# A change to a kernel

A Trainium2 kernel in raw Bass. Each change is traced through the code before it is run; then its result is given, and at the end why.

## The inputs

The reference program's inputs, by name, type and shape:

~~~text
x: float32 [2, 1024, 256]
ctx_1024: float32 [2, 64, 256]
mask_Bx1x1xS2_ff0: float32 [2, 1, 1, 64]
L0_attn_fwd_norm: float32 [256]
L0_attn_fwd_inproj: float32 [1024, 256]
L0_attn_fwd_convw: float32 [512, 4]
L0_attn_fwd_convb: float32 [512]
L0_attn_fwd_xproj: float32 [96, 512]
L0_attn_fwd_dtw: float32 [512, 64]
L0_attn_fwd_dtb: float32 [512]
L0_attn_fwd_Alog: float32 [512, 16]
L0_attn_fwd_Dp: float32 [512]
L0_attn_fwd_outproj: float32 [256, 512]
L0_attn_bwd_norm: float32 [256]
L0_attn_bwd_inproj: float32 [1024, 256]
L0_attn_bwd_convw: float32 [512, 4]
L0_attn_bwd_convb: float32 [512]
L0_attn_bwd_xproj: float32 [96, 512]
L0_attn_bwd_dtw: float32 [512, 64]
L0_attn_bwd_dtb: float32 [512]
L0_attn_bwd_Alog: float32 [512, 16]
L0_attn_bwd_Dp: float32 [512]
L0_attn_bwd_outproj: float32 [256, 512]
L0_attn_normf: float32 [256]
L0_xattn_Wq: float32 [256, 256]
L0_xattn_Wk: float32 [256, 256]
L0_xattn_Wv: float32 [256, 256]
L0_xattn_Wo: float32 [256, 256]
L0_ffn_ln1_g: float32 [256]
L0_ffn_ln1_b: float32 [256]
L0_ffn_ln2_g: float32 [256]
L0_ffn_ln2_b: float32 [256]
L0_ffn_w_qkv: float32 [256, 768]
L0_ffn_w_o: float32 [256, 256]
L0_ffn_w_gate: float32 [256, 8]
L0_ffn_w1: float32 [8, 256, 1024]
L0_ffn_b1: float32 [8, 1024]
L0_ffn_w2: float32 [8, 1024, 256]
L0_ffn_b2: float32 [8, 256]
L1_attn_norm_w: float32 [256]
L1_attn_in_proj_w: float32 [1024, 256]
L1_attn_conv_w: float32 [512, 1, 4]
L1_attn_conv_b: float32 [512]
L1_attn_x_proj_w: float32 [48, 512]
L1_attn_dt_proj_w: float32 [512, 16]
L1_attn_dt_proj_b: float32 [512]
L1_attn_A_log: float32 [512, 16]
L1_attn_D: float32 [512]
L1_attn_out_proj_w: float32 [256, 512]
L1_xattn_Wq: float32 [256, 256]
L1_xattn_bq: float32 [256]
L1_xattn_Wk: float32 [256, 256]
L1_xattn_bk: float32 [256]
L1_xattn_Wv: float32 [256, 256]
L1_xattn_bv: float32 [256]
L1_xattn_Wo: float32 [256, 256]
L1_xattn_bo: float32 [256]
L1_ffn_cn_w1: float32 [256, 256]
L1_ffn_cn_b1: float32 [256]
L1_ffn_cn_w2: float32 [256, 128]
L1_ffn_cn_b2: float32 [128]
L1_ffn_cn_w3: float32 [128, 64]
L1_ffn_cn_b3: float32 [64]
L1_ffn_cn_w4: float32 [64, 1]
L1_ffn_cn_b4: float32 [1]
L1_ffn_gc_w1: float32 [256, 128]
L1_ffn_gc_b1: float32 [128]
L1_ffn_gc_w2: float32 [128, 64]
L1_ffn_gc_b2: float32 [64]
L1_ffn_gc_w3: float32 [64, 1]
L1_ffn_gc_b3: float32 [1]
L1_ffn_adaptive_range: float32 [1]
~~~

## The kernel

This version passes the check below. Parts that the changes do not touch are left out, as marked.

~~~python
from contextlib import ExitStack
import concourse.bass as bass
from concourse import mybir
F32 = mybir.dt.float32
BF16 = mybir.dt.bfloat16
ACT = mybir.ActivationFunctionType
ALU = mybir.AluOpType
AX = mybir.AxisListType
P = 128
B, S, D = 2, 1024, 256
T = B * S
KD = D // P
CH = 512
NCH = T // CH
BCH = S // CH
EI = 512
EB = EI // P
NS = 16
# ... lines 19 to 21 left out
EPS = 1e-5
class Core:
    def __init__(self, nc, ctx, dram):
        self.nc, self.ctx, self.dram = nc, ctx, dram
# ... lines 26 to 29 left out
class Scope:
    def __init__(self, core):
        self.core, self.stack = core, ExitStack()
# ... lines 33 to 40 left out
        core = self.core
# ... lines 42 to 45 left out
        for sem in self.sems:
            core.nc.gpsimd.sem_clear(sem)
        core.cleared += self.sems
    def sb(self, name, shape, dt=F32):
        return self.stack.enter_context(self.core.nc.sbuf_tensor(self.tag + name, shape, dt))
    def psum(self, name, shape, dt=F32):
        return self.stack.enter_context(self.core.nc.psum_tensor(self.tag + name, shape, dt))
    def sem(self, name):
        self.sems.append(self.core.nc.alloc_semaphore(self.tag + name))
        return self.sems[-1]
# ... lines 56 to 62 left out
def start(core, consts):
    nc = core.nc
    with core.scope() as s:
        ident, ones = consts["ident"], consts["ones"]
# ... lines 67 to 87 left out
def norm(core, consts, src, dst, center, weight=None, bias=None, add_to=None, prefetch=()):
    with core.scope() as s:
        psum = s.psum("stat", [P, 2 * NCH, CH])
# ... lines 91 to 160 left out
        def _(act):
# ... lines 162 to 166 left out
            for c in range(NCH):
                act.wait_ge(var_ready, c + 1)
                act.activation(rstd[:, c, :], psum[:, c + NCH, :], ACT.Ln, bias=consts["eps"][:, 0:1])\
                   .then_inc(log_ready, 1)
            for c in range(NCH):
                act.wait_ge(log_ready, c + 1)
# ... lines 173 to 179 stand in the diff
    return units - lent(units)
def mixers(core, consts, xn, res, x, runs, post, source=None):
    dram = core.dram
    CHUNKS = [(r, b, c) for r in range(len(runs)) for b in range(B) for c in range(BCH)]
    NC = len(CHUNKS)
    PER_RUN = B * BCH
    steps = runs[0][2]
    with core.scope() as s:
        w_in = s.sb("w_in", [P, KD, 2 * EI])
        w_x = s.sb("w_x", [P, EB, XD])
        w_dt = s.sb("w_dt", [steps, EI])
        w_out = s.sb("w_out", [P, EB, D])
        taps = s.sb("taps", [P, EB * TAPS, P])
        cols = [s.sb(f"cols{r}", [P, 3, EB]) for r in range(len(runs))]
        a_neg = [s.sb(f"a_neg{r}", [P, EB * NS]) for r in range(len(runs))]
        in_x_loaded, in_z_loaded, x_loaded, dt_loaded, out_loaded, taps_loaded, small_loaded = (
            s.sem("in_x_loaded"), s.sem("in_z_loaded"), s.sem("x_loaded"), s.sem("dt_loaded"), s.sem("out_loaded"),
# ... lines 197 to 203 stand in the diff
        relu = pad[:, :, 0:CH]
        bc = s.sb("bc", [P, 2 * NS, CH])
        dbu = s.sb("dbu", [P, TERMS, CH])
        hc = s.sb("hc", [P, PRODUCTS, CH])
        y = [dx[:, p, 0:KD, :] for p in range(2)]
# ... lines 209 to 215 stand in the diff
        squares = [dx[:, 1, KD * j:KD * j + KD, :] for j in range(2)]
        ln_rstd = [gate[:, j, :] for j in range(2)]
        rms_rstd = [gate[:, KD + j, :] for j in range(2)]
        source_loaded = [s.sem(f"source_loaded{c}") for c in range(NCH)]
        ln_mean, ln_centered, ln_squared, ln_var = (s.sem("ln_mean"), s.sem("ln_centered"), s.sem("ln_squared"),
                                                    s.sem("ln_var"))
        ln_log, rms_log, ln_rstd_ready, rms_rstd_ready = (s.sem("ln_log"), s.sem("rms_log"), s.sem("ln_rstd_ready"),
                                                          s.sem("rms_rstd_ready"))
        xn_ready, res_ready = s.sem("xn_ready"), s.sem("res_ready")
        work_ready = [s.sem("work_ready0"), s.sem("work_ready1")]
        work_free = [s.sem("work_free0"), s.sem("work_free1")]
        a_ready, x_scaled, z_scaled, front = s.sem("a_ready"), s.sem("x_scaled"), s.sem("z_scaled"), s.sem("front")
        u_ready, gate_ready, soft_step, soft_ready = (s.sem("u_ready"), s.sem("gate_ready"), s.sem("soft_step"),
                                                      s.sem("soft_ready"))
        dt_ready, dx_ready, stored = s.sem("dt_ready"), s.sem("dx_ready"), s.sem("stored")
# ... lines 231 to 267 stand in the diff
            r, b, c = CHUNKS[g]
            if not runs[r][3]:
                return t[:, k, (b * BCH + c) * CH:(b * BCH + c + 1) * CH]
# ... lines 271 to 273 left out
        def _(sp):
            def reload(w, tile_part, key, loaded):
                sp.wait_ge(work_ready[w % 2], w // 2 + 1)
                sp.dma_start(tile_part, key).then_inc(loaded, 16)
            def store_rows(g):
                w = tile["rows", g, 0]
                sp.wait_ge(work_free[w % 2], w // 2 + 1)
# ... lines 281 to 288 left out
            sp.dma_start(w_in[:, :, 0:EI], dram[f"{first}_in"][:, :, 0:EI]).then_inc(in_x_loaded, 16)
            sp.dma_start(taps[:], dram[f"{first}_taps"]).then_inc(taps_loaded, 16)
            for r, run in enumerate(runs):
                sp.dma_start(cols[r][:], dram[f"{run[0]}_cols"]).then_inc(small_loaded, 16)
                sp.dma_start(a_neg[r][:], dram[f"{run[0]}_alog"]).then_inc(small_loaded, 16)
            sp.dma_start(w_x[:], dram[f"{first}_x"]).then_inc(x_loaded, 16)
            sp.dma_start(w_dt[:], dram[f"{first}_dt"]).then_inc(dt_loaded, 16)
            sp.dma_start(w_in[:, :, EI:2 * EI], dram[f"{first}_in"][:, :, EI:2 * EI]).then_inc(in_z_loaded, 16)
            sp.dma_start(w_out[:], dram[f"{first}_out"]).then_inc(out_loaded, 16)
            store_rows(0)
            for n in range(0, NS, 2):
                spread(0, n)
            for g in range(NC):
                if g + 2 < NC and (g + 2) % PER_RUN == 0:
                    name = runs[CHUNKS[g + 2][0]][0]
# ... lines 304 to 316 stand in the diff
                if g + 1 < NC:
                    for n in range(0, NS, 2):
                        sp.wait_ge(product_ready, own((g + 1) * UNITS - NS + n + 2))
                        spread(g + 1, n)
        @block.tensor
        def _(pe):
            def mean(c):
                if source is not None:
# ... lines 325 to 347 left out
            def conv(g, m, j):
                w, source = tile["conv", g, m], tile["x", g, m]
# ... lines 350 to 356 left out
            def in_z(g, m, k):
                w = tile["gate", g, m]
                if k == 0:
                    pe.wait_ge(z_scaled, KD * (CHUNKS[g][0] + 1))
                    pe.wait_ge(work_free[w % 2], w // 2)
                mm = pe.matmul(bank(w), w_in[:, k, EI + m * P:EI + (m + 1) * P], tokens(xn, k, g),
                               start=(k == 0), stop=(k == KD - 1))
                if k == KD - 1:
                    mm.then_inc(work_ready[w % 2], 1)
            def rows(g, k):
                w = tile["rows", g, 0]
                if k == 0:
                    pe.wait_ge(x_loaded, 16 * (CHUNKS[g][0] + 1))
                    if g:
                        pe.wait_ge(u_ready, g)
                    else:
                        for source in (tile["conv", 0, EB - 2], tile["conv", 0, EB - 1]):
                            pe.wait_ge(work_free[source % 2], source // 2 + 1)
                    pe.wait_ge(work_free[w % 2], w // 2)
                mm = pe.matmul(bank(w)[0:XD], w_x[:, k, :], u[:, g % 2, k, :], start=(k == 0), stop=(k == EB - 1))
                if k == EB - 1:
                    mm.then_inc(work_ready[w % 2], 1)
            def steps_of(g, m):
                w, source = tile["dt", g, m], tile["rows", g, 0]
                if m == 0:
                    pe.wait_ge(dt_loaded, 16 * (CHUNKS[g][0] + 1))
                    pe.wait_ge(work_free[source % 2], source // 2 + 1)
                pe.wait_ge(work_free[w % 2], w // 2)
                pe.matmul(bank(w), w_dt[:, m * P:(m + 1) * P], xd[0:steps, :], start=True, stop=True)\
                  .then_inc(work_ready[w % 2], 1)
            def total(g, i):
# ... lines 388 to 402 stand in the diff
                    pe.wait_ge(out_loaded, 16 * (CHUNKS[g][0] + 1))
                    pe.wait_ge(y_ready, EB * (g + 1))
                    pe.wait_ge(work_free[w % 2], w // 2)
                mm = pe.matmul(bank(w), w_out[:, k, m * P:(m + 1) * P], dx[:, g % 2, k, :], start=(k == 0), stop=(k == EB - 1))
                if k == EB - 1:
                    mm.then_inc(work_ready[w % 2], 1)
            def var(g, k):
                w = tile["var", g, 0]
                if k == 0:
                    pe.wait_ge(squared, g + 1)
                    pe.wait_ge(work_free[w % 2], w // 2)
                mm = pe.matmul(bank(w), consts["ones"][:], square[g % 2][:, k, :], start=(k == 0), stop=(k == KD - 1))
                if k == KD - 1:
                    mm.then_inc(work_ready[w % 2], 1)
# ... lines 417 to 423 left out
            for m in range(EB):
                for j in range(TAPS):
                    conv(0, m, j)
            variance(1)
            mean(3)
            for k in range(EB):
                rows(0, k)
            for m in range(EB):
                steps_of(0, m)
# ... lines 433 to 438 stand in the diff
                for i in range(UNITS):
# ... lines 440 to 457 stand in the diff
            if post is not None:
                for k in range(KD):
                    var(NC - 1, k)
        @block.vector
        def _(dve):
            def scan(g, i):
                unit = g * UNITS + i
                begin = 0.0 if CHUNKS[g][2] == 0 else state[:, i:i + 1]
                if CHUNKS[g][2] and i == 0:
                    dve.wait_ge(kept, (g + 1) // 2 * (UNITS // 2))
                    dve.wait_ge(kept_lent, (g + 1) // 2 * sum(LENT))
# ... lines 469 to 477 stand in the diff
                dve.wait_ge(scanned, unit + 1)
                at = unit % SCANS
                if LENT[i - 1]:
                    dve.tensor_copy(state[:, i:i + 1], psum[:, at, CH - 1:CH]).then_inc(kept, 1)
                else:
                    dve.tensor_copy(state[:, i - 1:i + 1].unsqueeze(2), psum[:, at - 1:at + 1, CH - 1:CH]).then_inc(kept, 1)
            def weigh(unit):
                n = unit % NS
                dve.wait_ge(scanned, unit + 1)
                if unit % UNITS < NS:
                    dve.wait_ge(row_loaded[n // 2], 16 * (unit // UNITS + 1))
                if unit >= PRODUCTS:
# ... lines 490 to 501 stand in the diff
                                  ALU.subtract).then_inc(ln_centered, 1)
            def scale_xn(c):
                dve.wait_ge(rms_rstd_ready, c + 1)
                dve.tensor_tensor(xn[:, :, at(c)], res[:, :, at(c)],
                                  rms_rstd[c % 2].unsqueeze(1).to_broadcast([P, KD, CH]), ALU.mult).then_inc(xn_ready, 1)
            def add_res(g, m):
                if m == 0 and g < NCH:
                    dve.wait_ge(res_ready, KD * (g + 1))
                for other in (tile["out", g, 0], tile["out", g, 1]):
                    dve.wait_ge(work_ready[other % 2], other // 2 + 1)
                w = tile["out", g, m]
                dve.tensor_tensor(y[g % 2][:, m, :], bank(w), tokens(res, m, g), ALU.add).then_inc(work_free[w % 2], 1)
            def scale_y(g, m):
                dve.wait_ge(rstd_ready, g + 1)
                dve.scalar_tensor_tensor(out=y[g % 2][:, m, :], in0=y[g % 2][:, m, :], scalar=post[:, m:m + 1], in1=rstd[g % 2],
                                         op0=ALU.mult, op1=ALU.mult).then_inc(normed, 1)
            center(0)
            center(1)
            scale_xn(0)
# ... lines 521 to 531 stand in the diff
                    unit = g * UNITS + i
                    if g == 0 and i in (4, 8):
                        scale_xn(KD + i // 4 - 1)
                    scan(g, i)
                    if CHUNKS[g][2] + 1 < BCH and i % 2:
# ... lines 537 to 554 stand in the diff
                for m in range(KD):
                    scale_y(NC - 1, m)
        @block.scalar
        def _(act):
# ... lines 559 to 563 left out
            def rms_of(c):
# ... lines 565 to 567 left out
                act.activation(rms_rstd[c % 2], stat(c, 1), ACT.Ln, bias=consts["eps"][:, 1:2], scale=1.0 + EPS)\
# ... lines 569 to 571 left out
            def ln_of(c):
                if c >= 2:
                    act.wait_ge(res_ready, KD * (c - 1))
                act.activation(ln_rstd[c % 2], stat(c, 1), ACT.Ln, bias=consts["eps"][:, 0:1]).then_inc(ln_log, 1)
                act.wait_ge(ln_log, c + 1)
                act.activation(ln_rstd[c % 2], ln_rstd[c % 2], ACT.Exp, scale=-0.5).then_inc(ln_rstd_ready, 1)
            def silu_conv(m):
                w = tile["conv", 0, m]
                act.wait_ge(work_ready[w % 2], w // 2 + 1)
                act.activation(u[:, 0, m, :], bank(w), ACT.Silu, bias=cols[0][:, 0, m:m + 1])\
                   .then_inc(work_free[w % 2], 1)
            def store_x(g, m):
                w = tile["x", g, m]
                if m == 0:
                    act.wait_ge(front, g + 1)
                act.wait_ge(work_ready[w % 2], w // 2 + 1)
                act.activation(pad[:, m, TAPS - 1:TAPS - 1 + CH], bank(w), ACT.Copy).then_inc(work_free[w % 2], 1)
# ... lines 589 to 595 stand in the diff
            def silu_u(g):
                for w in (tile["conv", g, EB - 2], tile["conv", g, EB - 1]):
                    act.wait_ge(work_free[w % 2], w // 2 + 1)
# ... lines 599 to 610 stand in the diff
                w = tile["rows", g, 0]
                if g:
                    act.wait_ge(stored, 16 * g)
                act.wait_ge(work_ready[w % 2], w // 2 + 1)
                act.activation(xd[:], bank(w)[0:XD], ACT.Copy).then_inc(work_free[w % 2], 1)
# ... lines 616 to 631 stand in the diff
                act.activation(square[g % 2], y[g % 2], ACT.Square).then_inc(squared, 1)
            def log_var(g):
                w = tile["var", g, 0]
                act.wait_ge(work_ready[w % 2], w // 2 + 1)
                act.activation(rstd[g % 2], bank(w), ACT.Ln, bias=consts["eps"][:, 0:1]).then_inc(work_free[w % 2], 1)
            def exp_var(g):
                w = tile["var", g, 0]
                act.wait_ge(work_free[w % 2], w // 2 + 1)
                act.activation(rstd[g % 2], rstd[g % 2], ACT.Exp, scale=-0.5).then_inc(rstd_ready, 1)
            def decay(g, i):
                unit = g * UNITS + i
                if i % NS == 0:
                    act.wait_ge(dt_ready, unit // NS + 1)
                if unit >= SCANS and LENT[(unit - SCANS) % UNITS]:
# ... lines 646 to 652 stand in the diff
            square_x(1)
            rms_of(0)
            ln_of(0)
            square_x(2)
            act.wait_ge(small_loaded, 32 * len(runs))
            for r in range(len(runs)):
                act.activation(a_neg[r][:], a_neg[r][:], ACT.Exp).then_inc(a_ready, 1)
            for r in range(len(runs)):
                act.wait_ge(a_ready, len(runs) + r)
                act.activation(a_neg[r][:], a_neg[r][:], ACT.Copy, scale=-1.0).then_inc(a_ready, 1)
# ... lines 663 to 671 left out
            for m in range(EB):
                store_steps(0, m)
# ... lines 674 to 677 left out
            act.wait_ge(a_ready, 2 * len(runs))
            for g in range(NC):
                for i in range(UNITS):
                    decay(g, i)
                    if g == 0 and i == 5:
                        rms_of(3)
# ... lines 684 to 711 stand in the diff
                square_y(NC - 1)
                log_var(NC - 1)
                exp_var(NC - 1)
        @block.gpsimd
        def _(pool):
            def scale_in(r, z, k):
                half = w_in[:, k, z * EI:(z + 1) * EI]
                pool.wait_ge((in_x_loaded, in_z_loaded)[z], 16 * (r + 1))
                pool.tensor_scalar(half, half, runs[r][1][:, k:k + 1], None, ALU.mult)\
                    .then_inc((x_scaled, z_scaled)[z], 1)
            def scale_res(c):
                pool.wait_ge(xn_ready, c + 1)
                pool.wait_ge(ln_rstd_ready, c + 1)
                for k in range(KD):
                    pool.tensor_tensor(res[:, k, at(c)], res[:, k, at(c)], ln_rstd[c % 2], ALU.mult).then_inc(res_ready, 1)
            def begin_pad(g):
                if g:
                    pool.wait_ge(dt_ready, EB * g)
                if CHUNKS[g][2] == 0:
                    pool.memset(pad[:, :, 0:TAPS - 1], 0.0).then_inc(front, 1)
# ... lines 732 to 739 stand in the diff
                elif g >= 2 and post is not None:
                    pool.wait_ge(normed, KD * (g - 1))
                elif g >= 2:
# ... lines 743 to 753 stand in the diff
                else:
                    w = tile["out", g, m]
                    pool.wait_ge(work_free[w % 2], w // 2 + 1)
                pool.tensor_tensor(tokens(x, m, g), tokens(x, m, g), y[g % 2][:, m, :], ALU.add).then_inc(x_added, 1)
            def term(g, i):
                unit = g * UNITS + i
                n = i % NS
                if n == 0:
                    pool.wait_ge(dx_ready, unit // NS + 1)
                if i < NS:
                    pool.wait_ge(row_loaded[n // 2], 16 * (g + 1))
                if unit >= TERMS:
                    pool.wait_ge(scanned, unit - TERMS + 1)
                pool.tensor_tensor(dbu[:, unit % TERMS, :], dx[:, g % 2, i // NS, :], bc[:, 2 * n, :], ALU.mult)\
                    .then_inc(dbu_ready, 1)
            def weigh_lent(unit):
                i = unit % UNITS
                pool.wait_ge(scanned, unit + 1)
# ... lines 772 to 784 stand in the diff
            for g in range(NC):
                for i in range(UNITS):
                    if g == 0 and i in (12, 18):
                        scale_res(KD + (i - 12) // 6)
# ... lines 789 to 812 stand in the diff
HD = D // H
SK = 64
QT = S // P
HB = P // HD
PAIRS = H // 2
def cross_attention(core, consts, name, x, causal):
    dram = core.dram
    with core.scope() as s:
        w = s.sb("w", [P, 4, KD, D])
        bias = s.sb("bias", [P, 3, KD])
# ... lines 823 to 842 left out
        SC, GB = 0, 4
# ... lines 844 to 896 left out
        def _(pe):
# ... lines 898 to 926 left out
            def var(c):
                if c < 2:
                    pe.wait_ge(squared, c + 1)
                    for k in range(KD):
                        mm = pe.matmul(stat_bank(c, 1), consts["ones"][:], square[:, c % 2, k, :],
                                       start=(k == 0), stop=(k == KD - 1))
                else:
                    pe.wait_ge(centered, c + 1)
                    pe.wait_ge(square_paired, c - 1)
                    mm = pe.matmul(stat_bank(c, 1), consts["ones"][:], pair[:, 1, :], start=True, stop=True)
                mm.then_inc(var_ready, 1)
# ... lines 938 to 950 left out
            def rows(c, i):
                b, n = c // BCH, c * TILES + i
                if i == 0:
                    pe.wait_ge(q_stored, KD * (c + 1))
                if n == 0:
                    pe.wait_ge(kd_ready, B * KD)
                    pe.wait_ge(k_stored, KD)
                    pe.wait_ge(vd_ready, B)
                if i < 2 and c:
                    pe.wait_ge(probs_ready, 4 * (c - 1) + 3 + i)
                if i >= 2:
                    pe.wait_ge(maxed, n - 1)
                late_here = causal and c % BCH == 0 and i == 0
                for hb in range(KD):
                    bank = banks[:, SC + 2 * (i % 2) + hb, :]
                    mm = pe.matmul(bank, q[:, hb, n * P:(n + 1) * P], kd[:, b, hb, :, :],
                                   start=True, stop=causal and not late_here)
                    if late_here:
                        pe.wait_ge(mask_ready, 1)
                        mm = pe.matmul(bank, consts["identb"][:], late[:, 0:SK].unsqueeze(1).to_broadcast([P, HB, SK]),
                                       start=False, stop=True)
                    if not causal:
                        if n == 0:
                            pe.wait_ge(mask_stored, 3 * 16)
                            pe.wait_ge(made, 3)
                        mm = pe.matmul(bank, ones3[:], maskb[:, b, :].unsqueeze(1).to_broadcast([3, HB, SK]),
                                       start=False, stop=True)
                mm.then_inc(scored, 1)
# ... lines 979 to 1034 left out
            def out(c):
                if c == 0:
                    pe.wait_ge(o_loaded, 16)
                pe.wait_ge(o_ready, KD * (c + 1))
                if c + 2 < NCH:
                    pe.wait_ge(q_stored, KD * (c + 3))
                for m in range(KD):
                    for k in range(KD):
                        mm = pe.matmul(banks[:, GB + m, :], w[:, 3, k, m * P:(m + 1) * P], o[:, c % 2, k, :],
                                       start=(k == 0), stop=(k == KD - 1))
                    mm.then_inc(out_ready, 1)
# ... lines 1046 to 1072 left out
        def _(dve):
# ... lines 1074 to 1078 left out
            def scale(c):
# ... lines 1080 to 1238 left out
        def _(pool):
# ... lines 1240 to 1256 left out
            def scale(c):
# ... lines 1258 to 1279 left out
WEIGHT_BANKS = (2, 3, 7)
E = 8
F = 1024
FB = F // P
def self_attention(core, consts, x, h, res, lns, zero):
    dram = core.dram
    with core.scope() as s:
# ... lines 1287 to 1331 left out
        UNITS = [(t, 0) for t in range(4)] + [(t, 1) for t in range(QT)]
# ... lines 1333 to 1395 left out
        def _(pe):
# ... lines 1397 to 1439 left out
            def max_tile(q, k):
# ... lines 1441 to 1451 left out
                bank = banks[:, i % 2, :]
# ... lines 1453 to 1466 left out
            def weight_tile(q, u, j):
# ... lines 1468 to 1480 left out
                bank = banks[:, WEIGHT_BANKS[i % len(WEIGHT_BANKS)], :]
# ... lines 1482 to 1543 left out
            for t in range(B * QT):
                bank = banks[:, t // 2 % 4, :]
# ... lines 1546 to 1670 left out
        def _(act):
# ... lines 1672 to 1676 left out
            def rstd_of(c):
# ... lines 1678 to 1680 left out
                act.activation(rstd[:, c % 2, 0, :], banks[:, VARS[c], :], ACT.Ln, bias=consts["eps"][:, 1:2],
                               scale=1.0 + EPS).then_inc(h_log, 1)
# ... lines 1683 to 1690 left out
            def split_qk(c, m):
# ... lines 1692 to 1695 left out
                act.activation(parts[:, c % 2, 0, m, :], banks[:, QK_BANKS[c][m], :], ACT.Copy,
                               scale=HD ** -0.5 if m < KD else 1.0).then_inc(split, 1)
# ... lines 1698 to 1788 left out
def experts(core, consts, h, res, x, xs_d, blank):
    dram = core.dram
    with core.scope() as s:
        NT = B * QT
        w_gate = s.sb("w_gate", [P, KD, E])
        b2 = s.sb("b2", [E, D])
        before = s.sb("before", [P, E, E])
# ... lines 1796 to 1802 left out
        shifted, prob, rank, kept, gate, picked, mask, count = (small[:, n] for n in range(8))
# ... lines 1804 to 1813 left out
        place = s.sb("place", [P, 2, NT], mybir.dt.int32)
# ... lines 1815 to 1834 left out
        loaded, step, exp_done, logits_ready = s.sem("loaded"), s.sem("step"), s.sem("exp_done"), s.sem("logits_ready")
        turned_ready, ht_ready = s.sem("turned_ready"), s.sem("ht_ready")
        mask_ready, counted, gate_ready, flat_ready, gate_stored = (
# ... lines 1838 to 1847 left out
        bias_ready, half_ready, y_ready, y_turned, added = (s.sem("bias_ready"), s.sem("half_ready"), s.sem("y_ready"),
# ... lines 1849 to 1883 left out
        def _(pe):
# ... lines 1885 to 1950 left out
            def bias(t2):
# ... lines 1952 to 2068 left out
        def _(act):
# ... lines 2070 to 2082 left out
            for b in range(NB):
                for f in range(FB):
# ... lines 2085 to 2088 left out
                    act.activation(hidden[:, b % 2, f, :], up[:, f, :], ACT.Gelu_apprx_tanh,
                                   bias=w1[:, b % 2, KD * F + f:KD * F + f + 1]).then_inc(hidden_ready, 1)
# ... lines 2091 to 2111 left out
def coupling(core, consts, r, x, out):
    dram = core.dram
    CYCLES = 3
    with core.scope() as s:
# ... lines 2116 to 2136 left out
        psum = s.psum("psum", [P, 8, CH])
        loaded, made, step = s.sem("loaded"), s.sem("made"), s.sem("step")
# ... lines 2139 to 2255 left out
        def _(dve):
            count = [1]
# ... lines 2258 to 2289 left out
def cols(a, n):
    return a.reshape(n, P).T
def rows(a):
    return a.reshape(-1, P, a.shape[-1]).transpose(1, 0, 2)
# ... lines 2294 to 2373 left out
def program(nc, dram, out, stages=range(6)):
    with ExitStack() as ctx:
        core = Core(nc, ctx, dram)
        def sb(name, shape, dt=F32):
            return ctx.enter_context(nc.sbuf_tensor(name, shape, dt))
        x = sb("x", [P, KD, T])
        consts = {"ident": sb("ident", [P, P]), "ones": sb("ones", [P, P]),
                  "eps": sb("eps", [P, 2]), "one": sb("one", [P, 1]), "norms": sb("norms", [P, 4, KD]), "identb": sb("identb", [P, P], BF16),
                  "head_mask": sb("head_mask", [P, HB]),
                  "pair_mask": sb("pair_mask", [P, 2])}
# ... lines 2384 to 2424 left out
    dram = {k: nc.dram_tensor(f"in_{k}", v.shape, mybir.dt.from_np(v.dtype), kind="ExternalInput").ap()
            for k, v in arrays.items()}
# ... lines 2427 to 2431 left out
~~~

## The check

Each version is built for the chip and then run in the instruction-level simulator with its race detector on. The run must end, and the outputs must be finite and agree with the reference within bounds. A version can fail by a data race, a semaphore race, a deadlock, NaN or inf, wrong values, a read of memory that it has not written, or a refusal by the build. The simulator fills memory that was never written with NaN and refuses most reads of bytes that still belong to an earlier tile.

## Change 1, to the kernel above

~~~diff
--- before.py
+++ after.py
@@ -173,7 +173,8 @@
                 act.activation(rstd[:, c, :], rstd[:, c, :], ACT.Exp, scale=-0.5).then_inc(rstd_ready, 1)
 UNITS = EB * NS
 SCANS, TERMS, PRODUCTS = 4, 3, 4
-LENT = [i < 3 * NS and i % 4 == 2 for i in range(UNITS)]
+LENT = [i < 3 * NS and i % NS in (2, 6, 8, 12, 14) for i in range(UNITS)]
+GATED, STEPS = 12, 6
 def lent(units):
     return units // UNITS * sum(LENT) + sum(LENT[:units % UNITS])
 def own(units):
@@ -197,7 +198,7 @@
             s.sem("taps_loaded"), s.sem("small_loaded"))
         first = runs[0][0]
         u = s.sb("u", [P, 2, EB, CH])
-        dt = s.sb("dt", [P, 2, EB, CH])
+        dt = s.sb("dt", [P, STEPS, CH])
         dx = s.sb("dx", [P, 2, EB, CH])
         gate = s.sb("gate", [P, EB, CH])
         pad = s.sb("pad", [P, EB, CH + TAPS - 1])
@@ -209,7 +210,8 @@
         square = [dx[:, p, KD:2 * KD, :] for p in range(2)]
         rstd = [dx[:, p, KD, :] for p in range(2)]
         xd = s.sb("xd", [XD, CH])
-        hs = s.sb("hs", [P, CH])
+        hs = s.sb("hs", [P, 2, CH])
+        skip_in = s.sb("skip_in", [P, EB, P])
         state = s.sb("state", [P, UNITS])
         psum = s.psum("psum", [P, 8, CH])
         rows_d = core.nc.dram_tensor(f"{first}_rows", (2, 2 * NS, CH), F32, kind="Internal").ap()
@@ -231,37 +233,47 @@
         row_loaded = [s.sem(f"row_loaded{n}") for n in range(NS // 2)]
         decay_ready, dbu_ready, scanned, kept = (s.sem("decay_ready"), s.sem("dbu_ready"), s.sem("scanned"),
                                                  s.sem("kept"))
-        product_ready, product_used, y_read, y_ready = (s.sem("product_ready"), s.sem("product_used"),
-                                                        s.sem("y_read"), s.sem("y_ready"))
+        product_ready, product_used, skip_made, y_ready = (s.sem("product_ready"), s.sem("product_used"),
+                                                           s.sem("skip_made"), s.sem("y_ready"))
         product_lent, kept_lent = s.sem("product_lent"), s.sem("kept_lent")
         squared, rstd_ready, normed, x_added = (s.sem("squared"), s.sem("rstd_ready"), s.sem("normed"),
                                                 s.sem("x_added"))
         block = s.block()
         tile = {}
-        def place(kind, g, count):
-            for m in range(count):
+        def place(kind, g, which):
+            for m in which:
                 tile[kind, g, m] = len(tile)
-        for kind, count in (("x", EB), ("conv", EB), ("rows", 1), ("dt", EB)):
-            place(kind, 0, count)
-        place("x", 1, EB)
+        for kind, count in (("x", EB), ("conv", EB), ("rows", 1), ("dt", EB), ("gate", EB)):
+            place(kind, 0, range(count))
+        place("x", 1, range(EB))
         for g in range(NC + 1):
             if g + 1 < NC:
-                place("conv", g + 1, EB)
+                place("conv", g + 1, range(EB))
+            if 0 < g < NC:
+                place("gate", g, (EB - 1,))
             if g:
-                place("out", g - 1, KD)
+                place("out", g - 1, range(KD))
             if g + 1 < NC:
-                place("rows", g + 1, 1)
-                place("dt", g + 1, EB)
+                place("rows", g + 1, (0,))
+                place("gate", g + 1, (0,))
+                place("dt", g + 1, range(EB))
             if g and post is not None:
-                place("var", g - 1, 1)
-            if g < NC:
-                place("gate", g, EB)
+                place("var", g - 1, (0,))
+            if g + 1 < NC:
+                place("gate", g + 1, (1,))
             if g + 2 < NC:
-                place("x", g + 2, EB)
+                place("x", g + 2, range(EB))
+            if g + 1 < NC:
+                place("gate", g + 1, (2,))
         def bank(w):
             return psum[:, SCANS + 2 + w % 2, :]
         def at(c):
             return slice(c * CH, (c + 1) * CH)
+        def step(g, e):
+            return dt[:, (g * EB + e) % STEPS, :]
+        def steps2(g, half):
+            first_of = (g * EB + 2 * half) % STEPS
+            return dt[:, first_of:first_of + 2, :]
         def stat(c, var):
             return psum[:, SCANS + c % 2 if var else c, :]
         def tokens(t, k, g):
@@ -304,13 +316,14 @@
                     reload(tile["x", g + 1, EB - 1], w_in[:, :, 0:EI], dram[f"{name}_in"][:, :, 0:EI], in_x_loaded)
                     reload(tile["conv", g + 1, EB - 1], taps[:], dram[f"{name}_taps"], taps_loaded)
                     reload(tile["rows", g + 1, 0], w_x[:], dram[f"{name}_x"], x_loaded)
+                if g + 1 < NC and (g + 1) % PER_RUN == 0:
+                    name = runs[CHUNKS[g + 1][0]][0]
+                    reload(tile["gate", g, EB - 1], w_in[:, :, EI:2 * EI], dram[f"{name}_in"][:, :, EI:2 * EI], in_z_loaded)
                 if g + 1 < NC:
                     store_rows(g + 1)
                 if g + 2 < NC and (g + 2) % PER_RUN == 0:
+                    name = runs[CHUNKS[g + 2][0]][0]
                     reload(tile["dt", g + 1, EB - 1], w_dt[:], dram[f"{name}_dt"], dt_loaded)
-                if g + 1 < NC and (g + 1) % PER_RUN == 0:
-                    name = runs[CHUNKS[g + 1][0]][0]
-                    reload(tile["gate", g, EB - 1], w_in[:, :, EI:2 * EI], dram[f"{name}_in"][:, :, EI:2 * EI], in_z_loaded)
                 if g and g % PER_RUN == 0:
                     name = runs[CHUNKS[g][0]][0]
                     reload(tile["out", g - 1, KD - 1], w_out[:], dram[f"{name}_out"], out_loaded)
@@ -388,15 +401,20 @@
                 unit = g * UNITS + i
                 block_no, n = unit // NS, unit % NS
                 if n == 0 and block_no >= 2:
-                    pe.wait_ge(y_read, block_no - 1)
+                    pe.wait_ge(y_ready, block_no - 1)
                 elif n == 0:
                     pe.wait_ge(ln_log, block_no + 3)
+                if i == 0:
+                    pe.wait_ge(skip_made, (CHUNKS[g][0] + 1) * EB)
+                if n == 0:
+                    pe.matmul(psum[:, SCANS + block_no % 2, :], skip_in[:, i // NS, :],
+                              u[:, g % 2, i // NS, :], start=True, stop=False)
                 if LENT[i]:
                     pe.wait_ge(product_lent, lent(unit + 1))
                 else:
                     pe.wait_ge(product_ready, own(unit + 1))
                 pe.matmul(psum[:, SCANS + block_no % 2, :], consts["ident"][:], hc[:, unit % PRODUCTS, :],
-                          start=(n == 0), stop=(n == NS - 1)).then_inc(product_used, 1)
+                          start=False, stop=(n == NS - 1)).then_inc(product_used, 1)
             def out(g, m, k):
                 w = tile["out", g, m]
                 if k == 0:
@@ -433,6 +451,9 @@
             variance(2)
             for m in range(EB):
                 for k in range(KD):
+                    in_z(0, m, k)
+            for m in range(EB):
+                for k in range(KD):
                     in_x(1, m, k)
             variance(3)
             for g in range(NC):
@@ -440,18 +461,24 @@
                     total(g, i)
                     if g + 1 < NC and i < 16:
                         conv(g + 1, i // TAPS, i % TAPS)
-                    if g and 16 <= i < 24:
-                        out(g - 1, (i - 16) // EB, i % EB)
-                    if g + 1 < NC and 24 <= i < 28:
-                        rows(g + 1, i - 24)
-                    if g + 1 < NC and i in (30, 31, 34, 35):
-                        steps_of(g + 1, (30, 31, 34, 35).index(i))
-                    if g and post is not None and 36 <= i < 38:
-                        var(g - 1, i - 36)
-                    if i in (38, 39) or 42 <= i < 48:
-                        in_z(g, (38, 42, 44, 46).index(i - i % KD), i % KD)
+                    if g and i in (16, 17):
+                        in_z(g, EB - 1, i - 16)
+                    if g and 18 <= i < 26:
+                        out(g - 1, (i - 18) // EB, (i - 18) % EB)
+                    if g + 1 < NC and 26 <= i < 30:
+                        rows(g + 1, i - 26)
+                    if g + 1 < NC and i in (30, 31):
+                        in_z(g + 1, 0, i - 30)
+                    if g + 1 < NC and i in (32, 33, 36, 37):
+                        steps_of(g + 1, (32, 33, 36, 37).index(i))
+                    if g and post is not None and 38 <= i < 40:
+                        var(g - 1, i - 38)
+                    if g + 1 < NC and i in (46, 47):
+                        in_z(g + 1, 1, i - 46)
                     if g + 2 < NC and 50 <= i < 58:
                         in_x(g + 2, (i - 50) // KD, i % KD)
+                    if g + 1 < NC and i in (62, 63):
+                        in_z(g + 1, 2, i - 62)
             for m in range(KD):
                 for k in range(EB):
                     out(NC - 1, m, k)
@@ -469,9 +496,9 @@
                 dve.wait_ge(decay_ready, unit + 1)
                 dve.wait_ge(dbu_ready, unit + 1)
                 h = psum[:, unit % SCANS, :]
-                if LENT[i] and lent(unit):
-                    dve.wait_ge(product_lent, lent(unit))
-                dve.tensor_tensor_scan(hs[:] if LENT[i] else h, h, dbu[:, unit % TERMS, :], begin, ALU.mult, ALU.add)\
+                if LENT[i] and lent(unit) > 1:
+                    dve.wait_ge(product_lent, lent(unit) - 1)
+                dve.tensor_tensor_scan(hs[:, lent(unit) % 2, :] if LENT[i] else h, h, dbu[:, unit % TERMS, :], begin, ALU.mult, ALU.add)\
                    .then_inc(scanned, 1)
             def keep(g, i):
                 unit = g * UNITS + i
@@ -490,12 +517,16 @@
                     dve.wait_ge(product_used, unit - PRODUCTS + 1)
                 dve.tensor_tensor(hc[:, unit % PRODUCTS, :], psum[:, unit % SCANS, :], bc[:, 2 * n + 1, :], ALU.mult)\
                    .then_inc(product_ready, 1)
-            def skip(block_no):
+            def times_gate(block_no):
                 g, e = block_no // EB, block_no % EB
                 dve.wait_ge(product_used, NS * (block_no + 1))
-                dve.scalar_tensor_tensor(out=dx[:, g % 2, e, :], in0=u[:, g % 2, e, :],
-                                         scalar=cols[CHUNKS[g][0]][:, 2, e:e + 1], in1=psum[:, SCANS + block_no % 2, :],
-                                         op0=ALU.mult, op1=ALU.add).then_inc(y_read, 1)
+                dve.wait_ge(gate_ready, g + 1)
+                dve.tensor_tensor(dx[:, g % 2, e, :], psum[:, SCANS + block_no % 2, :], gate[:, e, :], ALU.mult)\
+                   .then_inc(y_ready, 1)
+            def keep_gate(m):
+                w = tile["gate", 0, m]
+                dve.wait_ge(work_ready[w % 2], w // 2 + 1)
+                dve.tensor_copy(gate[:, m, :], bank(w)).then_inc(work_free[w % 2], 1)
             def center(c):
                 dve.wait_ge(ln_mean, c + 1)
                 dve.tensor_tensor(res[:, :, at(c)], x[:, :, at(c)], stat(c, 0).unsqueeze(1).to_broadcast([P, KD, CH]),
@@ -521,11 +552,15 @@
             center(2)
             scale_xn(1)
             center(3)
-            dve.wait_ge(soft_ready, 1)
+            for m in range(2):
+                keep_gate(m)
             for e in range(EB):
-                dve.tensor_tensor(dt[:, 0, e, :], dt[:, 0, e, :], relu[:, e, :], ALU.add).then_inc(dt_ready, 1)
+                dve.wait_ge(soft_ready, e // 2 + 1)
+                dve.tensor_tensor(step(0, e), step(0, e), relu[:, e, :], ALU.add).then_inc(dt_ready, 1)
                 dve.wait_ge(dt_ready, e + 1)
-                dve.tensor_tensor(dx[:, 0, e, :], dt[:, 0, e, :], u[:, 0, e, :], ALU.mult).then_inc(dx_ready, 1)
+                dve.tensor_tensor(dx[:, 0, e, :], step(0, e), u[:, 0, e, :], ALU.mult).then_inc(dx_ready, 1)
+                if e < 2:
+                    keep_gate(2 + e)
             dve.wait_ge(small_loaded, 32 * len(runs))
             for g in range(NC):
                 for i in range(UNITS):
@@ -537,18 +572,14 @@
                         keep(g, i)
                     if unit and not LENT[(unit - 1) % UNITS]:
                         weigh(unit - 1)
-                    if i % NS == 3 and unit >= NS:
-                        skip(unit // NS - 1)
-                    if g and i == 26:
-                        add_res(g - 1, 0)
-                    if g and i == 27:
-                        add_res(g - 1, 1)
-                    if g and post is not None and i == 46:
-                        scale_y(g - 1, 0)
-                    if g and post is not None and i == 47:
-                        scale_y(g - 1, 1)
+                    if i % NS == GATED and unit >= NS:
+                        times_gate(unit // NS - 1)
+                    if g and i in (29, 30):
+                        add_res(g - 1, i - 29)
+                    if g and post is not None and i in (48, 49):
+                        scale_y(g - 1, i - 48)
             weigh(NC * UNITS - 1)
-            skip(NC * EB - 1)
+            times_gate(NC * EB - 1)
             for m in range(KD):
                 add_res(NC - 1, m)
             if post is not None:
@@ -589,7 +620,7 @@
             def store_conv(g, m):
                 w = tile["conv", g, m]
                 if m == 0 and g >= 2:
-                    act.wait_ge(y_read, EB * (g - 1))
+                    act.wait_ge(y_ready, EB * (g - 1))
                 act.wait_ge(work_ready[w % 2], w // 2 + 1)
                 act.activation(u[:, g % 2, m, :], bank(w), ACT.Identity, bias=cols[CHUNKS[g][0]][:, 0, m:m + 1])\
                    .then_inc(work_free[w % 2], 1)
@@ -599,12 +630,11 @@
                 act.activation(u[:, g % 2, :, :], u[:, g % 2, :, :], ACT.Silu).then_inc(u_ready, 1)
             def store_gate(g, m):
                 w = tile["gate", g, m]
-                if m == 0 and g:
-                    act.wait_ge(y_ready, EB * g)
+                act.wait_ge(y_ready, EB * (g - 1) + m + 1)
                 act.wait_ge(work_ready[w % 2], w // 2 + 1)
                 act.activation(gate[:, m, :], bank(w), ACT.Copy).then_inc(work_free[w % 2], 1)
             def silu_gate(g):
-                for w in (tile["gate", g, EB - 2], tile["gate", g, EB - 1]):
+                for w in (tile["gate", g, m] for m in range(EB)):
                     act.wait_ge(work_free[w % 2], w // 2 + 1)
                 act.activation(gate[:], gate[:], ACT.Silu).then_inc(gate_ready, 1)
             def store_rows(g):
@@ -616,16 +646,18 @@
             def store_steps(g, m):
                 w, bias = tile["dt", g, m], cols[CHUNKS[g][0]][:, 1, m:m + 1]
                 act.wait_ge(work_ready[w % 2], w // 2 + 1)
-                act.activation(dt[:, g % 2, m, :], bank(w), ACT.Abs, bias=bias)
+                act.activation(step(g, m), bank(w), ACT.Abs, bias=bias)
                 act.activation(relu[:, m, :], bank(w), ACT.Relu, bias=bias).then_inc(work_free[w % 2], 1)
             def soft_exp(g):
                 for w in (tile["dt", g, EB - 2], tile["dt", g, EB - 1]):
                     act.wait_ge(work_free[w % 2], w // 2 + 1)
-                act.activation(dt[:, g % 2, :, :], dt[:, g % 2, :, :], ACT.Exp, scale=-1.0).then_inc(soft_step, 1)
+                for half in range(2):
+                    act.activation(steps2(g, half), steps2(g, half), ACT.Exp, scale=-1.0).then_inc(soft_step, 1)
             def soft_log(g):
-                act.wait_ge(soft_step, g + 1)
-                act.activation(dt[:, g % 2, :, :], dt[:, g % 2, :, :], ACT.Ln, bias=consts["one"][:, 0:1])\
-                   .then_inc(soft_ready, 1)
+                for half in range(2):
+                    act.wait_ge(soft_step, 2 * g + half + 1)
+                    act.activation(steps2(g, half), steps2(g, half), ACT.Ln, bias=consts["one"][:, 0:1])\
+                       .then_inc(soft_ready, 1)
             def square_y(g):
                 for w in (tile["out", g, 0], tile["out", g, 1]):
                     act.wait_ge(work_free[w % 2], w // 2 + 1)
@@ -646,7 +678,7 @@
                     act.wait_ge(scanned, unit - SCANS + 1)
                 elif unit >= SCANS:
                     act.wait_ge(product_ready, own(unit - SCANS + 1))
-                act.activation(psum[:, unit % SCANS, :], dt[:, g % 2, i // NS, :], ACT.Exp,
+                act.activation(psum[:, unit % SCANS, :], step(g, i // NS), ACT.Exp,
                                scale=a_neg[CHUNKS[g][0]][:, i:i + 1]).then_inc(decay_ready, 1)
             act.preload_act_table_set("natural_log_exp_and_others")
             square_x(0)
@@ -684,28 +716,34 @@
                         ln_of(3)
                     if g == 0 and i < EB:
                         store_x(1, i)
+                    if g and i == 3:
+                        store_gate(g, 2)
                     if g + 1 < NC and i in (9, 13, 17, 21):
                         store_conv(g + 1, i // 4 - 2)
-                    if g + 1 < NC and i == 22:
+                    if g and i == 22:
+                        store_gate(g, EB - 1)
+                    if i == 23:
+                        silu_gate(g)
+                    if g + 1 < NC and i == 23:
                         silu_u(g + 1)
-                    if g and post is not None and i == 32:
+                    if g and post is not None and i == 34:
                         square_y(g - 1)
-                    if g + 1 < NC and i == 33:
+                    if g + 1 < NC and i == 35:
                         store_rows(g + 1)
-                    if g + 1 < NC and i in (36, 37, 40, 41):
-                        store_steps(g + 1, (36, 37, 40, 41).index(i))
-                    if g + 1 < NC and i == 42:
+                    if g + 1 < NC and i == 36:
+                        store_gate(g + 1, 0)
+                    if g + 1 < NC and i in (38, 39, 42, 43):
+                        store_steps(g + 1, (38, 39, 42, 43).index(i))
+                    if g + 1 < NC and i == 44:
                         soft_exp(g + 1)
-                    if g and post is not None and i == 44:
+                    if g and post is not None and i == 46:
                         log_var(g - 1)
-                    if g + 1 < NC and i == 44:
+                    if g + 1 < NC and i == 46:
                         soft_log(g + 1)
-                    if g and post is not None and i == 44:
+                    if g and post is not None and i == 46:
                         exp_var(g - 1)
-                    if i in (46, 49, 51, 53):
-                        store_gate(g, (46, 49, 51, 53).index(i))
-                    if i == 55:
-                        silu_gate(g)
+                    if g + 1 < NC and i == 51:
+                        store_gate(g + 1, 1)
                     if g + 2 < NC and i in (57, 59, 61, 63):
                         store_x(g + 2, (i - 57) // 2)
             if post is not None:
@@ -732,8 +770,8 @@
                 else:
                     pool.tensor_copy(pad[:, :, 0:TAPS - 1], pad[:, :, CH:CH + TAPS - 1]).then_inc(front, 1)
             def add_relu(g, e):
-                pool.wait_ge(soft_ready, g + 1)
-                pool.tensor_tensor(dt[:, g % 2, e, :], dt[:, g % 2, e, :], relu[:, e, :], ALU.add).then_inc(dt_ready, 1)
+                pool.wait_ge(soft_ready, 2 * g + e // 2 + 1)
+                pool.tensor_tensor(step(g, e), step(g, e), relu[:, e, :], ALU.add).then_inc(dt_ready, 1)
             def times_u(g, e):
                 if g >= 2 and e < KD:
                     pool.wait_ge(x_added, KD * (g - 1))
@@ -743,11 +781,12 @@
                     w = tile["out", g - 2, KD - 1]
                     pool.wait_ge(work_ready[w % 2], w // 2 + 1)
                 pool.wait_ge(dt_ready, EB * g + e + 1)
-                pool.tensor_tensor(dx[:, g % 2, e, :], dt[:, g % 2, e, :], u[:, g % 2, e, :], ALU.mult).then_inc(dx_ready, 1)
-            def times_gate(g, e):
-                pool.wait_ge(y_read, EB * g + e + 1)
-                pool.wait_ge(gate_ready, g + 1)
-                pool.tensor_tensor(dx[:, g % 2, e, :], dx[:, g % 2, e, :], gate[:, e, :], ALU.mult).then_inc(y_ready, 1)
+                pool.tensor_tensor(dx[:, g % 2, e, :], step(g, e), u[:, g % 2, e, :], ALU.mult).then_inc(dx_ready, 1)
+            def make_skip(r, e):
+                if r and e == 0:
+                    pool.wait_ge(product_used, r * PER_RUN * UNITS - NS + 1)
+                pool.tensor_scalar(skip_in[:, e, :], consts["ident"][:], cols[r][:, 2, e:e + 1], None, ALU.mult)\
+                    .then_inc(skip_made, 1)
             def add_x(g, m):
                 if post is not None:
                     pool.wait_ge(normed, KD * g + m + 1)
@@ -772,13 +811,16 @@
                 if unit >= PRODUCTS:
                     pool.wait_ge(product_used, unit - PRODUCTS + 1)
                 if CHUNKS[unit // UNITS][2] + 1 < BCH:
-                    pool.tensor_copy(state[:, i:i + 1], hs[:, CH - 1:CH]).then_inc(kept_lent, 1)
-                pool.tensor_tensor(hc[:, unit % PRODUCTS, :], hs[:], bc[:, 2 * (i % NS) + 1, :], ALU.mult)\
+                    pool.tensor_copy(state[:, i:i + 1], hs[:, lent(unit) % 2, CH - 1:CH]).then_inc(kept_lent, 1)
+                pool.tensor_tensor(hc[:, unit % PRODUCTS, :], hs[:, lent(unit) % 2, :], bc[:, 2 * (i % NS) + 1, :], ALU.mult)\
                     .then_inc(product_lent, 1)
             begin_pad(0)
             for z in range(2):
                 for k in range(KD):
                     scale_in(0, z, k)
+            pool.wait_ge(small_loaded, 32 * len(runs))
+            for e in range(EB):
+                make_skip(0, e)
             scale_res(0)
             scale_res(1)
             begin_pad(1)
@@ -789,24 +831,23 @@
                     if i >= TERMS and LENT[i - TERMS]:
                         weigh_lent(g * UNITS + i - TERMS)
                     term(g, i)
-                    if g and i in (3, 5, 7, 9):
-                        times_gate(g - 1, (i - 3) // 2)
                     if g + 2 < NC and (g + 2) % PER_RUN == 0 and i in (20, 22):
                         scale_in(CHUNKS[g + 2][0], 0, (i - 20) // 2)
-                    if g + 1 < NC and i in (47, 48, 50, 51):
-                        add_relu(g + 1, (47, 48, 50, 51).index(i))
-                    if g + 2 < NC and i == 52:
+                    if g + 1 < NC and (g + 1) % PER_RUN == 0 and i in (25, 27):
+                        scale_in(CHUNKS[g + 1][0], 1, (i - 25) // 2)
+                    if g + 1 < NC and 49 <= i < 53:
+                        add_relu(g + 1, i - 49)
+                    if g + 2 < NC and i == 53:
                         begin_pad(g + 2)
-                    if g + 1 < NC and i in (53, 54):
-                        times_u(g + 1, i - 51)
+                    if g + 1 < NC and i in (54, 55):
+                        times_u(g + 1, i - 52)
                     if g and i in (56, 57):
                         add_x(g - 1, i - 56)
                     if g + 1 < NC and i in (59, 61):
                         times_u(g + 1, (i - 59) // 2)
-                    if g and g % PER_RUN == 0 and i in (11, 13):
-                        scale_in(CHUNKS[g][0], 1, (i - 11) // 2)
-            for e in range(EB):
-                times_gate(NC - 1, e)
+                    if g + 1 < NC and (g + 1) % PER_RUN == 0 and i == 62:
+                        for e in range(EB):
+                            make_skip(CHUNKS[g + 1][0], e)
             for m in range(KD):
                 add_x(NC - 1, m)
 H = 16
~~~

### Trace

1. Hunks in order.
- LENT: 15 lent units a chunk, all even, plus GATED=12 and STEPS=6.
- dt becomes a six-slot ring; hs gets two slots; skip_in [P,4,P] is new.
- y_read goes, skip_made comes; tile order moves gate tiles; step and steps2 index dt.
- sp: the z-half reload moves earlier.
- PE total: a skip_in matmul opens each block, and y_ready replaces y_read; in_z(0) enters the prologue; the slots of in_z, out, rows, steps and var shift.
- DVE: scan uses hs slot lent%2; skip becomes times_gate; keep_gate copies chunk 0's gate tiles in the prologue; add_res and scale_y shift.
- ACT: store_conv, store_gate, silu_gate, steps, soft_exp and soft_log change waits and slots.
- Pool: add_relu and times_u use step; make_skip is new; times_gate leaves; scale_in(z) moves.

2. Space: dt goes from 16384 to 12288 bytes a partition, hs gains 2048 and skip_in takes 2048. The net is 0.

3. hs slots. Lent units come at 2, 6, 8, 12, 14, 18 and so on, with L = 0, 1, 2, 3, 4, 5. The scan of unit 8 (L=2) writes slot 0 and waits `product_lent >= 1`, which is unit 2's product. Across chunks L runs on: 15 at unit 66 uses slot 1, last used by L=13, and waits for 14. The pool's state copy precedes the product on the same Q7 core, and the product reads the same slot. Closed. `keep` reads psum[at-1] only where unit i-1 is not lent. There `weigh(unit-1)` follows the keep on DVE, so the `product_ready` wait in decay covers it.

4. Tile order. Numbers: x0 0-3, conv0 4-7, rows0 8, dt0 9-12, gate0 13-16, x1 17-20, conv1 21-24, rows1 25, gate(1,0) 26, dt1 27-30, gate(1,1) 31, x2 32-35, gate(1,2) 36, conv2 37-40, gate(1,3) 41, out0 42-43. PE in chunk 0 issues conv 0-15, rows 26-29, in_z(1,0) at 30, steps at 32/33/36/37, in_z(1,1) at 46, in_x at 50-57 and in_z(1,2) at 62. Chunk 1 adds in_z(1,3) at 16 and out at 18-25. The two orders agree.

5. steps2 starts at 0, 2 or 4, so it never wraps. store_steps(1,m) writes slots 4, 5, 0, 1 at ACT i=38 and later; decay last reads steps 0 and 1 at i=31, and the `product_ready` wait of decay(0,35), for unit 31, covers that read. The earlier read for dx (in the DVE prologue for chunk 0) is covered by dx_ready, through dbu and scanned. Closed.

6. Block opening. `total` waits ln_log (or y_ready for block_no-1) and skip_made before the skip matmul with `start=True, stop=False`. The later matmuls have start=False and accumulate. Banks 4 and 5 alternate by block. times_gate waits `product_used >= NS*(block_no+1)` before it reads the bank. make_skip for run r waits product_used `r*256-15`, which is the first unit of the last block; its increment comes after that block's skip matmul, and matmuls complete in order. Closed.

7. Gate cycle in steady state. store_gate(g,0) at i=36 of chunk g-1 waits y_ready 4(g-1)+1, given by DVE at i=28. store_gate(g,3) at i=22 waits 4g, given at i=12. silu_gate(g) at 23 precedes times_gate of the chunk's block 0 at i=28. No cycle.

8. The gate buffer has other names: `ln_rstd = [gate[:, j, :] for j in range(2)]` and `rms_rstd = [gate[:, KD + j, :] for j in range(2)]`. Before the change store_gate(0,0) came at i=46, after the norm phase had used them. Now `keep_gate(m)` writes `gate[:, m, :]` in the DVE prologue, at tiles 13 to 16. Are the norm's uses over by then?

9. Remaining norm uses in program order: pool `scale_res(0)` and `scale_res(1)` read gate slots 0 and 1. ACT rms_of(2) writes slot 2, ln_of(2) writes slot 0 and ln_of(3) writes slot 1 (the latter at g=0, i=5). rms_of(3) writes slot 3 at i=5. DVE scale_xn(2) and scale_xn(3) read slots 2 and 3 at i=4 and 8. Pool scale_res(2) and scale_res(3) read slots 0 and 1 at i=12 and 18. So several uses come after keep_gate in the kernel's own sequence.

10. Is keep_gate(1) ordered with the pool's read of `ln_rstd[1]` in scale_res(1)? keep_gate(1) has w=14 and waits `work_ready[0] >= 8`. That comes from in_z(0,1), which waits `work_free[0] >= 7` (tile 12 stored by ACT's store_steps(0,3)) and z_scaled. Pool issues the z scaling before scale_res. scale_res signals res_ready, whose printed waiters are add_res (much later) and ln_of(c) for c >= 2. ln_of(3), which waits 4, stands at i=5, after keep_gate in any order that can run: decay(0,4) waits product_ready, from DVE after its prologue. Nothing printed holds keep_gate(1) until scale_res(1) has read.

11. The unprinted variance(2) might carry a wait, since PE issues it before in_z(0). It could wait for squares and for bank 4's earlier readers, but a wait for res_ready 4 would be needed to close step 10. Its lines are left out. A second pair helps: ln_of(2) reads stat(2,1), the output of variance(2), and PE issues in_z(0,0) straight after variance(2). ln_of(2) waits for `res_ready` and that result, and writes slot 0. keep_gate(0) waits only for tile 13 and writes slot 0. in_z's printed waits name neither ln_log nor ln_rstd_ready. ACT and DVE therefore write slot 0 with no order between them.

12. Even with an order, values are lost: rms_of(3) at i=5 puts Ln and Exp results in slot 3 after keep_gate(3), and ln_of(3) puts them in slot 1. `silu_gate(0)` at i=23 then gates chunk 0 with rstd values. scale_xn(2) at i=4 may likewise read raw gate data in slot 2. The Trainium skill's overview says engines synchronise only through semaphores and calls unsynced access to one memory a real hazard.

13. Another such pair: silu_gate(0) at ACT i=23 writes all four slots in place, while pool scale_res(3) at i=18 reads slot 1. ACT decay(0,23) waits scanned or product_ready of unit 19. Scan 19 needs dbu_ready 20, from pool term 19, after scale_res(3). That one is ordered.

14. Ranking: the unordered accesses to gate in the prologue (keep_gate against ln_of(2) and scale_res(1)) come first and do not depend on data. Wrong values for chunk 0's gate follow certainly if the race were not reported. No deadlock or space fault was found. The forecast is a data race on the gate buffer, with wrong values as the fallback.

Verdict before the run: it fails with a data race (chance of passing: 3 in 100).

### Result

The version failed with a data race.

~~~text
RaceCondition: Single-core race (core 0)
WRITE(s3_gate) without proper synchronization with prior op READ(s3_gate) which is Pool instruction #19, but this WRITE is only synchronized with Pool instructions through #13.
Prior Instruction I-7201 :  PL TensorTensor out=[dt.float32@s2_res_set+2048:[[4096, 128], [1, 512]]] in=[dt.float32@s2_res_set+2048:[[4096, 128], [1, 512]], dt.float32@s3_gate_set:[[2048, 128], [1, 512]]] op=AluOpType.mult  update:S[s3_res_ready]++1
Current Instruction I-2163 : DVE TensorCopy wait:S[s3_work_ready1]>=7 out=[dt.float32@s3_gate_set:[[2048, 128], [1, 512]]] in=[dt.float32@s3_psum_set+3584:[[4096, 128], [1, 512]]]  update:S[s3_work_free1]++1
~~~

## Trying a fix

Steps 8 and 9 found it: keep_gate(0), `work_ready1` at 7, writes gate slot 0 while Pool #19, scale_res(0) at k=1, still reads it; DVE is synchronised only through #13. Distinct storage must outlive norm use. Separately, step 7 missed store_conv's impossible `y_ready` wait.

~~~diff
--- before.py
+++ after.py
@@ -217,6 +217,6 @@
         rows_d = core.nc.dram_tensor(f"{first}_rows", (2, 2 * NS, CH), F32, kind="Internal").ap()
         squares = [dx[:, 1, KD * j:KD * j + KD, :] for j in range(2)]
-        ln_rstd = [gate[:, j, :] for j in range(2)]
-        rms_rstd = [gate[:, KD + j, :] for j in range(2)]
+        ln_rstd = [dt[:, EB + j, :] for j in range(2)]
+        rms_rstd = [u[:, 1, KD + j, :] for j in range(2)]
         source_loaded = [s.sem(f"source_loaded{c}") for c in range(NCH)]
         ln_mean, ln_centered, ln_squared, ln_var = (s.sem("ln_mean"), s.sem("ln_centered"), s.sem("ln_squared"),
@@ -621,5 +621,5 @@
                 w = tile["conv", g, m]
                 if m == 0 and g >= 2:
-                    act.wait_ge(y_ready, EB * (g - 1))
+                    act.wait_ge(product_used, (g - 1) * UNITS - NS + 1)
                 act.wait_ge(work_ready[w % 2], w // 2 + 1)
                 act.activation(u[:, g % 2, m, :], bank(w), ACT.Identity, bias=cols[CHUNKS[g][0]][:, 0, m:m + 1])\
~~~

Dt slots 4 and 5 stay free until ACT i=38, after scale_res(3); u[1] slots 2 and 3 until i=17 and 21, after scale_xn(3). Space is unchanged. ACT i=9 formerly awaited times_gate at DVE i=12, which needs later decays; `product_used` 49 at g=2 instead proves the last skip matmul read u. Left-out uses of these buffers or another hidden fault remain the risk, but the printed orders favour passing. Chance of passing: 77 in 100.

The patched version passed the check.

The pass shows that the two hunks together are enough; neither was tested alone, so the `store_conv` deadlock rests on the printed order, and the patched version was not run on a chip. The patch cures the race and gives up no overlap: by i=9 the `product_used` count is already implied by the decays' own waits. That the left-out lines use neither new place was assumed.

## Why change 1 failed

The deciding rule is the checker's: a write must be ordered after an earlier read by another engine. Pool issues its z scalings before `scale_res(0)`, so `z_scaled`, which `in_z` waits for, proves nothing about that read. The matching signal is `res_ready` 2. In the passing kernel the first write of gate values, `store_gate(0, 0)`, stood at i=46 on ACT, behind Pool's work through the decay and scan waits.

The second fault has its own rule: an in-order queue must not wait for a signal that needs work queued behind the wait. Before the change the signal came from `skip` at i=3.

A chip could be harmed by the race too: the Trainium skill's overview says engines synchronise only through semaphores. Moreover `rms_of(3)` at i=5 overwrites the kept slot 3 on any schedule.

The trace in hindsight. The forecast of the trace was right. Steps 8 to 10 decided it; step 10 argued it for the sibling pair `keep_gate(1)` and `scale_res(1)`, slot 1, while the message names slot 0.

Step 7 checked only the gate waits, so its "No cycle" does not hold for the whole loop, and the deadlock that step 14 did not find was there. For g >= 1, `store_conv(g + 1, 0)` at ACT i=9 waits `y_ready` 4g, which `times_gate(4g-1)` gives at DVE i=12, behind `scan(g, 12)` and so behind `decay(g, 12)`. The patched version waits `product_used` 64g-15 there instead.

Step 11 rested on the left-out place of `ln_of(2)`; the missing order after `scale_res(0)` makes its claim likely. Step 12's overwrite of slot 3 holds, and the patched version lacks it.

To carry over. When a buffer's first write moves into the prologue, list every alias of it and find the chain of waits that orders each alias's last read or write before that write. An alias whose value is still needed after that write needs storage of its own, or the write has to stay behind the alias's last use. When a signal moves later in a loop (here i=3 to i=12), recheck every wait on it against the slot where the waiting engine stands.
